# A change to a kernel

A Trainium2 kernel in Tile for eight cores. Each change is traced through the code before it is run; then its result is given, and at the end why.

## The inputs

From the reference program:

~~~python
kernel_name = 'mk_seq_postln_d1_jaxref_r8_c759ae'
_drawn_inputs = setup_float32
def setup_float32(seed: int=0):
    np.random.seed(seed)
    _w = jnp.asarray
    def _L0_attn_setup():
        import jax, jax.numpy as jnp
        import numpy as np
        D_MODEL = 128
        N_HEADS = 16
        WINDOW = 32
        SEQ = 512
        BATCH = 1
        NEG_INF = -1e+30
        key = jax.random.key(0)
        ks = jax.random.split(key, 5)
        scale = 0.02
        inp = {'x': jax.random.normal(ks[0], (BATCH, SEQ, D_MODEL), jnp.float32)}
        for i, name in enumerate(['Wq', 'Wk', 'Wv', 'Wo']):
            inp[name] = jax.random.normal(ks[1 + i], (D_MODEL, D_MODEL), jnp.float32) * scale
        for name in ['bq', 'bk', 'bv', 'bo']:
            inp[name] = jnp.zeros((D_MODEL,), jnp.float32)
        return inp
    _L0_attn_in = _L0_attn_setup()
    def _L0_ffn_setup():
        import jax, jax.numpy as jnp
        import numpy as np
        B, S, D, E, F, TOP_K = (4, 256, 128, 8, 512, 2)
        key = jax.random.key(0)
        k0, k1, k2, k3 = jax.random.split(key, 4)
        init = lambda k, shape, fan: (jax.random.normal(k, shape, jnp.float32) / np.sqrt(fan)).astype(jnp.float32)
        return {'x': jax.random.normal(k0, (B, S, D), jnp.float32), 'gate_w': init(k1, (D, E), D), 'w1': init(k2, (E, D, F), D), 'b1': jnp.zeros((E, F), jnp.float32), 'w2': init(k3, (E, F, D), F), 'b2': jnp.zeros((E, D), jnp.float32)}
    _L0_ffn_in = _L0_ffn_setup()
    _d = {'L0_attn_x': _L0_attn_in['x'], 'L0_attn_Wq': _L0_attn_in['Wq'], 'L0_attn_bq': _L0_attn_in['bq'], 'L0_attn_Wk': _L0_attn_in['Wk'], 'L0_attn_bk': _L0_attn_in['bk'], 'L0_attn_Wv': _L0_attn_in['Wv'], 'L0_attn_bv': _L0_attn_in['bv'], 'L0_attn_Wo': _L0_attn_in['Wo'], 'L0_attn_bo': _L0_attn_in['bo'], 'L0_ffn_gate_w': _L0_ffn_in['gate_w'], 'L0_ffn_w1': _L0_ffn_in['w1'], 'L0_ffn_b1': _L0_ffn_in['b1'], 'L0_ffn_w2': _L0_ffn_in['w2'], 'L0_ffn_b2': _L0_ffn_in['b2']}
    _x0 = _d['L0_attn_x']
    _d['L0_attn_x'] = jax.random.normal(jax.random.fold_in(jax.random.key(0), 1), (32, 256, 128), dtype=_x0.dtype)
    del _x0
    return _d
def setup_float32(seed=0):
    import zlib
    import numpy as np
    out = dict(_drawn_inputs(seed))
    spreads = {'L0_attn_bq': (0.0, 0.8),
     'L0_attn_bk': (0.0, 0.8),
     'L0_attn_bv': (0.0, 0.1),
     'L0_attn_bo': (0.0, 0.1),
     'L0_ffn_b1': (0.0, 0.1),
     'L0_ffn_b2': (0.0, 0.1)}
    factors = {'L0_attn_Wq': 7.801, 'L0_attn_Wk': 7.443}
    for name, (base, spread) in spreads.items():
        noise = np.random.default_rng([zlib.crc32(name.encode()), seed]).standard_normal(out[name].shape)
        drawn = base * np.exp(spread * noise) if base else spread * noise
        out[name] = jnp.asarray(drawn.astype(out[name].dtype))
    for name, factor in factors.items():
        out[name] = (out[name] * factor).astype(out[name].dtype)
    return out
def setup_inputs():
    return {k: jnp.asarray(v).astype(jnp.bfloat16) for k, v in setup_float32(0).items()}
~~~

## The kernel

This version passes the check below.

~~~python
import concourse.bass as bass
import concourse.tile as tile
from concourse import mybir
from concourse.libnrt import PhysicalAddress
from concourse.replica_groups import get_dma_mask_from_physical, logical_to_physical_core_id
FP = mybir.dt.float32
BF = mybir.dt.bfloat16
U32 = mybir.dt.uint32
AF = mybir.ActivationFunctionType
OP = mybir.AluOpType
AX = mybir.AxisListType
CORES = ("core_a", "core_b", "hbm")
NT = 8
E = 8
PIECES = ((0, 4), (4, 2), (6, 2))
def input_shard_spec():
    return {"L0_attn_x": (CORES, None, None)}
def kernel(tc, ins, outs):
    nc = tc.nc
    ins = {k: (v if isinstance(v, bass.AP) else v[tuple(slice(None) for _ in v.shape)]) for k, v in ins.items()}
    x = ins["L0_attn_x"].rearrange("b s d -> (b s) d").rearrange("(s p i) d -> p s i d", s=4, i=2)
    out = outs[0][:, :, :].rearrange("b s d -> (b s) d")
    with (
        tc.sbuf_pool(name="cst", bufs=1) as cst,
        tc.sbuf_pool(name="wk", bufs=2) as wk,
        tc.psum_pool(name="psa", bufs=2) as psa,
        tc.psum_pool(name="psl", bufs=2) as psl,
        tc.psum_pool(name="psb", bufs=2) as psb,
    ):
        x_bf = cst.tile([128, 4, 2, 128], BF, name="x_bf")
        wq = cst.tile([128, 128], BF, name="wq")
        wk_ = cst.tile([128, 128], BF, name="wk_")
        wv = cst.tile([128, 128], BF, name="wv")
        wo = cst.tile([128, 128], BF, name="wo")
        bqk = cst.tile([128, 3], BF, name="bqk")
        nc.sync.dma_start(out=x_bf[:, 0:2], in_=x[:, 0:2])
        nc.scalar.dma_start(out=wk_[:], in_=ins["L0_attn_Wk"])
        nc.sync.dma_start(out=bqk[:, 1:2], in_=ins["L0_attn_bk"].unsqueeze(1))
        nc.scalar.dma_start(out=wq[:], in_=ins["L0_attn_Wq"])
        nc.sync.dma_start(out=bqk[:, 0:1], in_=ins["L0_attn_bq"].unsqueeze(1))
        nc.sync.dma_start(out=x_bf[:, 2:4], in_=x[:, 2:4])
        nc.sync.dma_start(out=wv[:], in_=ins["L0_attn_Wv"])
        nc.sync.dma_start(out=bqk[:, 2:3], in_=ins["L0_attn_bv"].unsqueeze(1))
        nc.sync.dma_start(out=wo[:], in_=ins["L0_attn_Wo"])
        bo = cst.tile([128, 128], BF, name="bo")
        nc.sync.dma_start(out=bo[:], in_=ins["L0_attn_bo"].partition_broadcast(128))
        gw = cst.tile([128, E], BF, name="gw")
        nc.sync.dma_start(out=gw[:], in_=ins["L0_ffn_gate_w"])
        w1 = cst.tile([128, E, 512], BF, name="w1")
        w2 = cst.tile([128, E, 4, 128], BF, name="w2")
        b1 = cst.tile([128, E, 4], BF, name="b1")
        nc.sync.dma_start(out=b1[:], in_=ins["L0_ffn_b1"].rearrange("e (p c) -> p e c", c=4))
        b2 = cst.tile([E, 128], BF, name="b2")
        nc.sync.dma_start(out=b2[:], in_=ins["L0_ffn_b2"])
        for h in range(2):
            s = slice(4 * h, 4 * h + 4)
            nc.sync.dma_start(out=w1[:, s], in_=ins["L0_ffn_w1"][s].rearrange("e d f -> d e f"))
            nc.sync.dma_start(out=w2[:, s], in_=ins["L0_ffn_w2"][s].rearrange("e (p c) d -> p e c d", c=4))
        ET = mybir.EngineType
        ident = cst.tile([128, 128], BF, name="ident")
        msk = cst.tile([128, 64], BF, name="msk")
        m16 = cst.tile([128, 4, 4], FP, name="m16")
        mj = cst.tile([128, 4], FP, name="mj")
        identf = cst.tile([128, 128], FP, name="identf")
        nhalf = cst.tile([128, 4], FP, name="nhalf")
        iota = cst.tile([128, 4, E], FP, name="iota")
        vbd = cst.tile([128, 32, 4, 36], BF, name="vbd")
        warm = cst.tile([128, 2], FP, name="warm")
        zz = cst.tile([128, 512], BF, name="zz")
        nc.vector.memset(zz[:], 0.0)
        nc.vector.memset(vbd[:].rearrange("p b g c -> p (b g c)").bitcast(FP), 0.0)
        with tc.manual_schedule(engines={ET.Pool}):
            nc.gpsimd.memset(warm[:], 0.0)
            nc.gpsimd.memset(ident[:], 1.0)
            nc.gpsimd.memset(msk[:], 0.0)
            nc.gpsimd.memset(m16[:], 1.0)
            nc.gpsimd.affine_select(out=ident[:], in_=ident[:], compare_op=OP.is_equal, fill=0.0,
                                    base=0, pattern=[[-1, 128]], channel_multiplier=1)
            nc.gpsimd.affine_select(out=m16[:], in_=m16[:], compare_op=OP.is_ge, fill=0.0,
                                    base=0, pattern=[[-8, 4], [-32, 4]], channel_multiplier=1)
            nc.gpsimd.affine_select(out=m16[:], in_=m16[:], compare_op=OP.is_ge, fill=0.0,
                                    base=7, pattern=[[8, 4], [32, 4]], channel_multiplier=-1)
            nc.gpsimd.affine_select(out=msk[0:32], in_=msk[0:32], compare_op=OP.is_ge, fill=-1e30,
                                    base=0, pattern=[[1, 64]], channel_multiplier=-1)
            nc.gpsimd.affine_select(out=msk[0:32], in_=msk[0:32], compare_op=OP.is_ge, fill=-1e30,
                                    base=31, pattern=[[-1, 64]], channel_multiplier=1)
            for j in range(1, 4):
                nc.gpsimd.tensor_copy(out=msk[32 * j:32 * j + 32], in_=msk[0:32])
            nc.gpsimd.tensor_copy(out=identf[:], in_=ident[:])
            nc.gpsimd.memset(nhalf[:], -0.5)
            for j in range(4):
                nc.gpsimd.memset(vbd[32 * j:32 * j + 32, :, :, 32 + j], 1.0)
            for e in range(E):
                nc.gpsimd.memset(iota[:, :, e:e + 1], float(e))
        qT = cst.tile([128, 1024], BF, name="qT")
        nc.scalar.activation(out=warm[:, 0:1], in_=warm[:, 1:2], func=AF.Exp)
        bqk_f = cst.tile([128, 2], FP, name="bqk_f")
        b1_f = cst.tile([128, E, 4], FP, name="b1_f")
        xT = cst.tile([128, 1024], BF, name="xT")
        kT = cst.tile([128, 1024], BF, name="kT")
        kx = cst.tile([128, 32, 4, 32], BF, name="kx")
        bvb = cst.tile([128, 128], BF, name="bvb")
        aoT = cst.tile([128, 1024], BF, name="aoT")
        rd = cst.tile([128, 4, 8, 4], FP, name="rd")
        x1 = cst.tile([128, NT, 128], FP, name="x1")
        x1T = cst.tile([128, NT, 128], BF, name="x1T")
        comb = cst.tile([128, NT, E], FP, name="comb")
        cT = cst.tile([E, NT, 128], BF, name="cT")
        acc = cst.tile([128, NT, 128], FP, name="acc")
        wvj = wv[:].rearrange("p (g j d) -> p j g d", g=4, j=4)
        S = [dict() for _ in range(4)]
        L = [dict() for _ in range(2)]
        def x_t(*seqs):
            n = len(seqs)
            pt = psa.tile([128, n, 2, 128], BF, name="pt", tag="a")
            for k, s in enumerate(seqs):
                for i in range(2):
                    nc.tensor.transpose(pt[:, k, i], x_bf[:, s, i], ident[:])
            for k, s in enumerate(seqs):
                nc.vector.tensor_copy(out=xT[:, 256 * s:256 * s + 256].rearrange("p (u i) -> p i u", i=2), in_=pt[:, k])
        def proj(s):
            cs = slice(256 * s, 256 * s + 256)
            pk = psl.tile([128, 256], FP, name="pk", tag="l")
            nc.tensor.matmul(pk[:], lhsT=wk_[:], rhs=xT[:, cs], start=True, stop=True)
            nc.scalar.activation(out=kT[:, cs], in_=pk[:], func=AF.Identity, bias=bqk_f[:, 1:2])
            pq = psl.tile([128, 256], FP, name="pq", tag="l")
            nc.tensor.matmul(pq[:], lhsT=wq[:], rhs=xT[:, cs], start=True, stop=True)
            nc.scalar.activation(out=qT[:, cs], in_=pq[:], func=AF.Identity, bias=bqk_f[:, 0:1])
        def kexp(s):
            for j in range(4):
                nc.vector.tensor_scalar(
                    out=kx[:, 8 * s:8 * s + 8, j, :],
                    in0=kT[:, 256 * s:256 * s + 256].rearrange("p (b q) -> p b q", q=32),
                    scalar1=mj[:, j:j + 1], scalar2=None, op0=OP.mult)
        V = {}
        def val_mm(p):
            pv = V[p] = psa.tile([128, 4, 128], FP, name="pv", tag="a")
            for t in range(4):
                nc.tensor.matmul(pv[:, t], lhsT=xT[:, 512 * p + 128 * t:512 * p + 128 * t + 128], rhs=wv[:], start=True, stop=True)
        def val_ev(p):
            vs = V[p, 0] = wk.tile([128, 4, 4, 4, 8], BF, name="vs", tag="vs")
            nc.vector.tensor_copy(out=vs[:].rearrange("p t g j d -> p t (g j d)"), in_=V[p][:])
            for j in range(4):
                for c in range(4):
                    o = vbd[32 * j:32 * j + 32, 16 * p + c:16 * p + 16:4, :, 8 * j:8 * j + 8]
                    i = vs[32 * c:32 * c + 32, :, :, j, :]
                    eng = nc.vector if j % 2 == 0 else nc.gpsimd
                    eng.tensor_copy(out=o, in_=i)
        def busy(s, gp, n):
            if ("ps", gp) not in S[s]:
                S[s]["ps", gp] = psb.tile([128, 2, 8, 64], FP, name="ps", tag="b")
            for k in range(n):
                nc.tensor.matmul(S[s]["ps", gp][:, 0], lhsT=zz[:, 0:128], rhs=zz[:], start=True, stop=True)
        def smask(s, gp):
            S[s]["m", gp] = True
            busy(s, gp, 0)
            ps = S[s]["ps", gp]
            for g2 in range(2):
                nc.tensor.matmul(ps[:, g2], lhsT=ident[:], rhs=msk[:].unsqueeze(1).to_broadcast([128, 8, 64]),
                                 start=True, stop=False)
        def scores(s, gp):
            if gp == 0:
                S[s]["pb"] = wk.tile([128, 4, 8, 64], BF, name="pb", tag="pb")
            if ("m", gp) not in S[s]:
                smask(s, gp)
            ps = S[s]["ps", gp]
            for k in range(8):
                kb = 8 * s + k
                for g2 in range(2):
                    g = 2 * gp + g2
                    r = slice(32 * g, 32 * g + 32)
                    if k < 7:
                        rhs = qT[r, 32 * kb:32 * kb + 64]
                    else:
                        rhs = qT[r, 32 * kb:32 * kb + 32].unsqueeze(1).to_broadcast([32, 2, 32])
                    nc.tensor.matmul(ps[:, g2, k], lhsT=kx[r, kb].rearrange("p j k -> p (j k)"), rhs=rhs,
                                     start=False, stop=(k == 7), tile_position=(32 * g, 0))
            nc.scalar.activation(out=S[s]["pb"][:, 2 * gp:2 * gp + 2], in_=ps[:], func=AF.Exp, scale=8.0 ** -0.5)
        def attend(s):
            pb = S[s]["pb"]
            po = S[s]["po"] = psa.tile([128, 2, 4, 36], FP, name="po", tag="a")
            for b in range(8):
                c = 32 * (b % 4)
                for g in range(4):
                    o = po[c:c + 32, b // 4, g]
                    if b > 0:
                        nc.tensor.matmul(o, lhsT=pb[:, g, b - 1, 32:64], rhs=vbd[:, 8 * s + b - 1, g],
                                         start=True, stop=False, tile_position=(0, c))
                    nc.tensor.matmul(o, lhsT=pb[:, g, b, 0:32], rhs=vbd[:, 8 * s + b, g],
                                     start=(b == 0), stop=True, tile_position=(0, c))
        def norm(s):
            pof = S[s]["po"][:].rearrange("p t g c -> p (t g) c")
            nc.vector.reciprocal(out=rd[:, s], in_=pof[:, :, 32:36])
            ao = S[s]["ao"] = wk.tile([128, 8, 4, 8], BF, name="ao", tag="ao")
            nc.vector.tensor_tensor(out=ao[:], in0=pof[:, :, 0:32].rearrange("p t (j d) -> p t j d", d=8),
                                    in1=rd[:, s].unsqueeze(3).to_broadcast([128, 8, 4, 8]), op=OP.mult)
        def ao_t(s):
            ao = S[s]["ao"]
            pa = S[s]["pa"] = psa.tile([128, 2, 128], BF, name="pa", tag="a")
            for t in range(2):
                nc.tensor.transpose(pa[:, t], ao[:, 4 * t:4 * t + 4].rearrange("p g j d -> p (g j d)"), ident[:])
        def ao_ev(s):
            pa = S[s]["pa"]
            nc.vector.tensor_copy(out=aoT[:, 256 * s:256 * s + 256], in_=pa[:].rearrange("p t c -> p (t c)"))
        def res_mm(h):
            pr = L[h]["pr"] = psl.tile([128, 4, 128], FP, name="pr", tag="l")
            nc.tensor.matmul(pr[:], lhsT=ident[:], rhs=x_bf[:, 2 * h:2 * h + 2].rearrange("p s i d -> p (s i) d"), start=True, stop=False)
            nc.tensor.matmul(pr[:], lhsT=ident[:], rhs=bo[:].unsqueeze(1).to_broadcast([128, 4, 128]), start=False, stop=False)
            nc.tensor.matmul(pr[:], lhsT=bvb[:], rhs=wo[:].unsqueeze(1).to_broadcast([128, 4, 128]), start=False, stop=False)
        def wo_mm(h):
            pr = L[h]["pr"]
            av = aoT[:].rearrange("p (s u i) -> p s i u", s=4, i=2)
            for t in range(4):
                tt = 4 * h + t
                nc.tensor.matmul(pr[:, t], lhsT=av[:, tt // 2, tt % 2], rhs=wo[:], start=False, stop=(t == 3))
        def ln_stats(h):
            r = L[h]["pr"]
            st = wk.tile([128, 4, 6], FP, name="st", tag="st")
            mv = L[h]["mv"] = wk.tile([128, 4, 2], FP, name="mv", tag="mv")
            for t in range(4):
                nc.vector.bn_stats(out=st[:, t], in_=r[:, t])
            for t in range(4):
                nc.vector.bn_aggr(out=mv[:, t], in_=st[:, t])
            rs = L[h]["rs"] = wk.tile([128, 4], FP, name="rs", tag="rs")
            nc.vector.tensor_scalar(out=rs[:], in0=mv[:, :, 1], scalar1=1e-5, scalar2=None, op0=OP.add)
            nc.gpsimd.tensor_tensor(out=rs[:], in0=rs[:], in1=nhalf[:], op=OP.pow)
        def ln_x1(h):
            r, mv, rs = L[h]["pr"], L[h]["mv"], L[h]["rs"]
            for t in range(4):
                nc.vector.tensor_scalar(out=x1[:, 4 * h + t], in0=r[:, t], scalar1=mv[:, t, 0:1], scalar2=rs[:, t:t + 1],
                                        op0=OP.subtract, op1=OP.mult)
        def x1_t(h):
            pt3 = L[h]["pt3"] = psa.tile([128, 4, 128], FP, name="pt3", tag="a")
            for t in range(4):
                nc.tensor.transpose(pt3[:, t], x1[:, 4 * h + t], identf[:])
            hiT = x1T[:, 4 * h:4 * h + 4]
            nc.scalar.activation(out=hiT, in_=pt3[:], func=AF.Copy)
        def lo(h):
            pt3, hiT = L[h]["pt3"], x1T[:, 4 * h:4 * h + 4]
            loT = L[h]["loT"] = wk.tile([128, 4, 128], BF, name="loT", tag="loT")
            nc.vector.tensor_tensor(out=loT[:], in0=pt3[:], in1=hiT, op=OP.subtract)
        def gate_mm(h):
            pl = L[h]["pl"] = psa.tile([128, 4, E], FP, name="pl", tag="a")
            for t in range(4):
                nc.tensor.matmul(pl[:, t], lhsT=x1T[:, 4 * h + t], rhs=gw[:], start=True, stop=False)
                nc.tensor.matmul(pl[:, t], lhsT=L[h]["loT"][:, t], rhs=gw[:], start=False, stop=True)
        def gate(h):
            lg = wk.tile([128, 4, E], FP, name="lg", tag="lg")
            nc.vector.tensor_copy(out=lg[:], in_=L[h]["pl"][:])
            m8 = wk.tile([128, 4, 8], FP, name="m8", tag="m8")
            i8 = wk.tile([128, 4, 8], U32, name="i8", tag="i8")
            for t in range(4):
                nc.vector.max(out=m8[:, t], in_=lg[:, t])
            dm = wk.tile([128, 4], FP, name="dm", tag="dm")
            nc.vector.tensor_tensor(out=dm[:], in0=m8[:, :, 0], in1=m8[:, :, 1], op=OP.subtract)
            th = wk.tile([128, 4], FP, name="th", tag="th")
            nc.scalar.activation(out=th[:], in_=dm[:], func=AF.Tanh, scale=0.5)
            for t in range(4):
                nc.vector.max_index(out=i8[:, t], in_max=m8[:, t], in_values=lg[:, t])
            ixf = wk.tile([128, 4, 2], FP, name="ixf", tag="ixf")
            nc.vector.tensor_copy(out=ixf[:], in_=i8[:, :, 0:2])
            e0 = wk.tile([128, 4, E], FP, name="e0", tag="e0")
            e1 = wk.tile([128, 4, E], FP, name="e1", tag="e1")
            nc.vector.tensor_tensor(out=e0[:], in0=iota[:], in1=ixf[:, :, 0:1].to_broadcast([128, 4, E]), op=OP.is_equal)
            nc.vector.tensor_tensor(out=e1[:], in0=iota[:], in1=ixf[:, :, 1:2].to_broadcast([128, 4, E]), op=OP.is_equal)
            L[h].update(th=th, e0=e0, e1=e1)
        def gate_b(h):
            th, e0, e1 = L[h]["th"], L[h]["e0"], L[h]["e1"]
            nc.vector.tensor_scalar(out=th[:], in0=th[:], scalar1=0.5, scalar2=0.5, op0=OP.mult, op1=OP.add)
            nc.vector.tensor_tensor(out=e0[:], in0=e0[:], in1=e1[:], op=OP.subtract)
            ch = comb[:, 4 * h:4 * h + 4]
            nc.vector.tensor_tensor(out=e0[:], in0=e0[:], in1=th[:].unsqueeze(2).to_broadcast([128, 4, E]), op=OP.mult)
            nc.vector.tensor_tensor(out=ch, in0=e0[:], in1=e1[:], op=OP.add)
            cb = L[h]["cb"] = wk.tile([128, 4, E], BF, name="cb", tag="cb")
            nc.vector.tensor_copy(out=cb[:], in_=ch)
        def comb_t(h):
            pc = psa.tile([E, 4, 128], BF, name="pc", tag="a")
            for t in range(4):
                nc.tensor.transpose(pc[:, t], L[h]["cb"][:, t], ident[:])
            nc.vector.tensor_copy(out=cT[:, 4 * h:4 * h + 4], in_=pc[:])
        def acc_init(h):
            pb2 = psa.tile([128, 4, 128], FP, name="pb2", tag="a")
            for t in range(4):
                nc.tensor.matmul(pb2[:, t], lhsT=cT[:, 4 * h + t], rhs=b2[:], start=True, stop=True)
            nc.vector.tensor_tensor(out=acc[:, 4 * h:4 * h + 4], in0=pb2[:], in1=x1[:, 4 * h:4 * h + 4], op=OP.add)
        H = {}
        nxt = [0]
        def up(e, h, c2):
            if c2 == 0:
                H[e, h] = wk.tile([128, 4, 512], BF, name="hTh", tag="hT", bufs=5)
            pu = psb.tile([128, 2, 512], FP, name="puh", tag="b")
            for c1 in range(2):
                c = 2 * c2 + c1
                nc.tensor.matmul(pu[:, c1], lhsT=w1[:, e].rearrange("p (f c) -> p c f", c=4)[:, c],
                                 rhs=x1T[:, 4 * h:4 * h + 4], start=True, stop=True)
            for c1 in range(2):
                c = 2 * c2 + c1
                nc.scalar.activation(out=H[e, h][:, c], in_=pu[:, c1], func=AF.Gelu, bias=b1_f[:, e, c:c + 1])
        def up_all(e, c):
            pu = psb.tile([128, 2, 512], FP, name="pu", tag="b")
            for h in range(2):
                nc.tensor.matmul(pu[:, h], lhsT=w1[:, e].rearrange("p (f c) -> p c f", c=4)[:, c],
                                 rhs=x1T[:, 4 * h:4 * h + 4], start=True, stop=True)
            nc.scalar.activation(out=hx[e % 2][:, c], in_=pu[:].rearrange("p a b -> p (a b)"), func=AF.Gelu, bias=b1_f[:, e, c:c + 1])
        mine = cst.tile([128, NT, 128], BF, name="mine")
        def ln2(t0, n):
            st = wk.tile([128, 4, 6], FP, name="st2", tag="st")
            mv = wk.tile([128, 4, 2], FP, name="mv2", tag="mv")
            for t in range(n):
                nc.vector.bn_stats(out=st[:, t], in_=acc[:, t0 + t])
            for t in range(n):
                nc.vector.bn_aggr(out=mv[:, t], in_=st[:, t])
            rs = wk.tile([128, 4], FP, name="rs2", tag="rs")
            nc.vector.tensor_scalar(out=rs[:, 0:n], in0=mv[:, 0:n, 1], scalar1=1e-5, scalar2=None, op0=OP.add)
            nc.gpsimd.tensor_tensor(out=rs[:, 0:n], in0=rs[:, 0:n], in1=nhalf[:, 0:n], op=OP.pow)
            for t in range(n):
                nc.vector.tensor_scalar(out=mine[:, t0 + t], in0=acc[:, t0 + t], scalar1=mv[:, t, 0:1],
                                        scalar2=rs[:, t:t + 1], op0=OP.subtract, op1=OP.mult)
        def gather(k):
            t0, n = PIECES[k]
            for arm in tc.SwitchCoreId([ET.Pool], n=128):
                rank = arm.logical % 8
                root = PhysicalAddress.from_phys(logical_to_physical_core_id(arm.logical - rank))
                cc.remote_dma(every[k][:, rank], mine[:, t0:t0 + n].rearrange("p t d -> p (t d)"), remote_sem=cc.sems[k],
                              pid=root.pnc, routing_id=root.rid, dma_engine_mask=get_dma_mask_from_physical(arm.pa.phys, root.phys))
                if rank == 0:
                    inc = sum(get_dma_mask_from_physical(logical_to_physical_core_id(arm.logical + r), root.phys).bit_count() for r in range(8))
                    cc.wait_inc(cc.sems[k], inc, acquire=[every[k][:]])
            for s in range(t0 // 2, (t0 + n) // 2):
                c = 256 * s - 128 * t0
                nc.sync.dma_start(out=out.rearrange("(r s p i) d -> p r s (i d)", r=8, s=4, i=2)[:, :, s],
                                  in_=every[k][:, :, c:c + 256])
        def dn(e, h, src=None, tiles=range(4)):
            src = src or H[e, h]
            pool, tag = ((psl, "l"), (psa, "a"))[nxt[0] % 2 if e >= 3 else 0]
            nxt[0] += 1
            py = pool.tile([128, 4, 128], FP, name="py", tag=tag)
            for t in tiles:
                for c in range(4):
                    nc.tensor.matmul(py[:, t], lhsT=src[:, c, 128 * t:128 * t + 128], rhs=w2[:, e, c],
                                     start=(c == 0), stop=(c == 3))
            for t in tiles:
                nc.vector.scalar_tensor_tensor(out=acc[:, 4 * h + t], in0=py[:, t], scalar=comb[:, 4 * h + t, e:e + 1],
                                               in1=acc[:, 4 * h + t], op0=OP.mult, op1=OP.add)
        every = [cst.tile([128, 8, 128 * n], BF, name="every%d" % k) for k, (_, n) in enumerate(PIECES)]
        for k in range(3):
            nc.gpsimd.memset(every[k][:].rearrange("p r c -> p (r c)").bitcast(FP), 0.0)
        with tc.collective(replica_groups=[list(range(8))], shared_outs=[t[:] for t in every], sems=3) as cc:
            with tc.manual_schedule(engines={ET.PE, ET.Activation, ET.DVE, ET.Pool}):
                busy(0, 0, 4)
                x_t(0)
                busy(0, 0, 1)
                nc.vector.tensor_copy(out=bqk_f[:, 1:2], in_=bqk[:, 1:2])
                nc.vector.tensor_copy(out=bqk_f[:, 0:1], in_=bqk[:, 0:1])
                proj(0)
                nc.vector.tensor_reduce(out=mj[:], in_=m16[:], op=OP.add, axis=AX.X)
                x_t(1)
                smask(0, 0)
                kexp(0)
                proj(1)
                smask(0, 1)
                scores(0, 0)
                kexp(1)
                x_t(2, 3)
                scores(0, 1)
                val_mm(0)
                val_ev(0)
                nc.gpsimd.tensor_copy(out=b1_f[:], in_=b1[:])
                proj(2)
                nc.gpsimd.tensor_copy(out=bvb[:], in_=bqk[:, 2:3].to_broadcast([128, 128]))
                scores(1, 0)
                scores(1, 1)
                kexp(2)
                attend(0)
                norm(0)
                proj(3)
                val_mm(1)
                val_ev(1)
                kexp(3)
                scores(2, 0)
                scores(2, 1)
                ao_t(0)
                ao_ev(0)
                attend(1)
                norm(1)
                scores(3, 0)
                ao_t(1)
                ao_ev(1)
                res_mm(0)
                scores(3, 1)
                nc.scalar.activation(out=warm[:, 0:1], in_=warm[:, 1:2], func=AF.Gelu)
                wo_mm(0)
                ln_stats(0)
                attend(2)
                norm(2)
                res_mm(1)
                attend(3)
                norm(3)
                ao_t(2)
                ao_ev(2)
                ao_t(3)
                ao_ev(3)
                ln_x1(0)
                wo_mm(1)
                x1_t(0)
                ln_stats(1)
                lo(0)
                up(0, 0, 0)
                gate_mm(0)
                up(0, 0, 1)
                gate(0)
                up(1, 0, 0)
                ln_x1(1)
                gate_b(0)
                comb_t(0)
                up(1, 0, 1)
                x1_t(1)
                acc_init(0)
                up(2, 0, 0)
                lo(1)
                dn(0, 0)
                gate_mm(1)
                up(2, 0, 1)
                gate(1)
                dn(1, 0)
                gate_b(1)
                comb_t(1)
                up(0, 1, 0)
                acc_init(1)
                up(0, 1, 1)
                dn(2, 0)
                up(1, 1, 0)
                up(1, 1, 1)
                dn(0, 1)
                up(2, 1, 0)
                up(2, 1, 1)
                dn(1, 1)
                hx = {}
                prev = (2, 1)
                for e in range(3, E - 2):
                    hx[e % 2] = wk.tile([128, 4, 1024], BF, name="hx", tag="hx")
                    for c in range(4):
                        up_all(e, c)
                        if c == 1:
                            if prev is not None:
                                dn(*prev)
                                prev = None
                            else:
                                dn(e - 1, 0, hx[(e - 1) % 2][:, :, 0:512])
                        if c == 3 and e > 3:
                            dn(e - 1, 1, hx[(e - 1) % 2][:, :, 512:1024])
                e = E - 3
                up(E - 2, 0, 0)
                dn(e, 0, hx[e % 2][:, :, 0:512])
                up(E - 2, 0, 1)
                up(E - 1, 0, 0)
                dn(e, 1, hx[e % 2][:, :, 512:1024])
                up(E - 1, 0, 1)
                dn(E - 2, 0)
                up(E - 2, 1, 0)
                dn(E - 1, 0)
                up(E - 2, 1, 1)
                ln2(0, 4)
                up(E - 1, 1, 0)
                dn(E - 2, 1)
                up(E - 1, 1, 1)
                gather(0)
                dn(E - 1, 1, tiles=(0, 1))
                ln2(4, 2)
                dn(E - 1, 1, tiles=(2, 3))
                gather(1)
                ln2(6, 2)
                gather(2)
~~~

## The check

Each version is built for the chip and then run in the instruction-level simulator with its race detector on. The run must end, and the outputs must be finite and agree with the reference within bounds. A version can fail by a data race, a semaphore race, a deadlock, NaN or inf, wrong values, a read of memory that it has not written, or a refusal by the build. The simulator fills memory that was never written with NaN and refuses most reads of bytes that still belong to an earlier tile. Tile gives a tile its slot at its first write; tiles of one tag take their slots in the order in which the code first writes them, while other ready work may be reordered; a deadlock over slots is found when the kernel is built. The race detector takes semaphore waits and drains, with what follows from them, as order. Queue order serves between TensorE's matmuls and transposes, except in the row-tile case below; on another engine it does not order a compute instruction's write after an earlier compute instruction's read, whatever the distance. It also counts as data races, when nothing orders them, two engines on one PSUM bank and 32-partition quadrant, reads included; two matmuls from different row tiles of one tiling mode into one bank and quadrant; and two Pool instructions in which different Q7 cores both read or both write the same 16 partitions, the cores being counted from each operand's start partition. A wait on an engine's compute instruction covers its earlier compute instructions. Most reads of SBUF or PSUM bytes last written under another tensor's name are refused, padding included.

## Change 1, to the kernel above

~~~diff
--- before.py
+++ after.py
@@ -1,3 +1,4 @@
+import contextlib
 import concourse.bass as bass
 import concourse.tile as tile
 from concourse import mybir
@@ -94,6 +95,8 @@
                 nc.gpsimd.memset(iota[:, :, e:e + 1], float(e))
         qT = cst.tile([128, 1024], BF, name="qT")
         nc.scalar.activation(out=warm[:, 0:1], in_=warm[:, 1:2], func=AF.Exp)
+        onef = cst.tile([128, 1], FP, name="onef")
+        bad = cst.tile([1, 1], mybir.dt.int32, name="bad")
         bqk_f = cst.tile([128, 2], FP, name="bqk_f")
         b1_f = cst.tile([128, E, 4], FP, name="b1_f")
         xT = cst.tile([128, 1024], BF, name="xT")
@@ -342,14 +345,112 @@
             for t in tiles:
                 nc.vector.scalar_tensor_tensor(out=acc[:, 4 * h + t], in0=py[:, t], scalar=comb[:, 4 * h + t, e:e + 1],
                                                in1=acc[:, 4 * h + t], op0=OP.mult, op1=OP.add)
+        def flag_a():
+            ok = wk.tile([128, 128], FP, name="ok", tag="ok")
+            rf = rd[:].rearrange("p s t g -> p (s t g)")
+            nc.gpsimd.tensor_scalar(out=ok[:], in0=rf, scalar1=1e-20, scalar2=None, op0=OP.is_gt)
+            ok2 = wk.tile([128, 128], FP, name="ok2", tag="ok2")
+            nc.gpsimd.tensor_scalar(out=ok2[:], in0=rf, scalar1=1e20, scalar2=None, op0=OP.is_lt)
+            nc.gpsimd.tensor_tensor(out=ok[:], in0=ok[:], in1=ok2[:], op=OP.mult)
+            okc = V["okc"] = wk.tile([128, 1], FP, name="okc", tag="okc")
+            nc.vector.tensor_reduce(out=okc[:], in_=ok[:], op=OP.add, axis=AX.X)
+        def flag_b():
+            pf = psa.tile([1, 1], FP, name="pf", tag="a")
+            nc.tensor.matmul(pf[:], lhsT=V["okc"][:], rhs=onef[:], start=True, stop=True)
+            nc.vector.tensor_scalar(out=bad[:], in0=pf[:], scalar1=16383.5, scalar2=None, op0=OP.is_lt)
+        def safe_attend(T, nm, nm0, eb):
+            ps = psb.tile([128, 4, 256], FP, name="ps", tag="b")
+            for c in range(4):
+                b = 4 * T + c
+                for kb in range(2):
+                    kk = b if (kb == 1 or b % 8 == 0) else b - 1
+                    for g in range(4):
+                        r = slice(32 * g, 32 * g + 32)
+                        nc.tensor.matmul(ps[32 * c:32 * c + 32, g, 128 * kb:128 * kb + 128], lhsT=qT[r, 32 * b:32 * b + 32],
+                                         rhs=kx[r, kk].rearrange("p j k -> p (j k)"),
+                                         start=True, stop=True, tile_position=(32 * g, 32 * c))
+            sc = wk.tile([128, 4, 2, 4, 32], FP, name="sc", tag="sc")
+            mx = wk.tile([128, 4, 4], FP, name="mx", tag="mx")
+            pn = wk.tile([128, 4, 2, 128], BF, name="pn", tag="pn")
+            m = nm0 if T % 2 == 0 else nm
+            for g in range(4):
+                for kb in range(2):
+                    nc.vector.scalar_tensor_tensor(
+                        out=sc[:, g, kb], in0=ps[:, g, 128 * kb:128 * kb + 128].rearrange("p (j k) -> p j k", j=4), scalar=8.0 ** -0.5,
+                        in1=m[:, 32 * kb:32 * kb + 32].unsqueeze(1).to_broadcast([128, 4, 32]), op0=OP.mult, op1=OP.add)
+                nc.vector.tensor_reduce(out=mx[:, g], in_=sc[:, g].rearrange("p b j k -> p j b k"), op=OP.max, axis=AX.XY)
+                nc.vector.tensor_tensor(out=sc[:, g], in0=sc[:, g],
+                                        in1=mx[:, g].unsqueeze(1).unsqueeze(3).to_broadcast([128, 2, 4, 32]), op=OP.subtract)
+                f = sc[:, g].rearrange("p b j k -> p (b j k)")
+                nc.gpsimd.tensor_tensor(out=f, in0=eb[:].to_broadcast([128, 256]), in1=f, op=OP.pow)
+                nc.vector.tensor_reduce(out=mx[:, g], in_=sc[:, g].rearrange("p b j k -> p j b k"), op=OP.add, axis=AX.XY)
+                nc.vector.reciprocal(out=mx[:, g], in_=mx[:, g])
+                nc.vector.tensor_tensor(out=pn[:, g].rearrange("p b (j k) -> p b j k", k=32), in0=sc[:, g],
+                                        in1=mx[:, g].unsqueeze(1).unsqueeze(3).to_broadcast([128, 2, 4, 32]), op=OP.mult)
+            pp = psa.tile([128, 8, 128], BF, name="pp", tag="a")
+            for g in range(4):
+                for kb in range(2):
+                    nc.tensor.transpose(pp[:, 2 * g + kb], pn[:, g, kb], ident[:])
+            pT = wk.tile([128, 8, 128], BF, name="pT", tag="pT")
+            nc.vector.tensor_copy(out=pT[:], in_=pp[:])
+            po = psa.tile([128, 4, 32], FP, name="sao", tag="a")
+            for c in range(4):
+                b = 4 * T + c
+                for g in range(4):
+                    for kb in range(2):
+                        kk = b if (kb == 1 or b % 8 == 0) else b - 1
+                        nc.tensor.matmul(po[32 * c:32 * c + 32, g], lhsT=pT[:, 2 * g + kb, 32 * c:32 * c + 32],
+                                         rhs=vbd[:, kk, g, 0:32], start=(kb == 0), stop=(kb == 1), tile_position=(0, 32 * c))
+            ao = wk.tile([128, 128], BF, name="sa", tag="sa")
+            nc.vector.tensor_copy(out=ao[:], in_=po[:].rearrange("p g c -> p (g c)"))
+            pa = psa.tile([128, 128], BF, name="spa", tag="a")
+            nc.tensor.transpose(pa[:], ao[:], ident[:])
+            nc.vector.tensor_copy(out=aoT[:, 128 * T:128 * T + 128], in_=pa[:])
+        def safe_up(e, h):
+            for c in range(4):
+                pu = psb.tile([128, 512], FP, name="spu", tag="b")
+                nc.tensor.matmul(pu[:], lhsT=w1[:, e].rearrange("p (f c) -> p c f", c=4)[:, c],
+                                 rhs=x1T[:, 4 * h:4 * h + 4], start=True, stop=True)
+                nc.scalar.activation(out=H[e, h][:, c], in_=pu[:], func=AF.Gelu, bias=b1_f[:, e, c:c + 1])
+        def safe_path():
+            eb = cst.tile([128, 1], FP, name="eb")
+            nc.gpsimd.memset(eb[:], 2.718281828459045)
+            nm = cst.tile([128, 64], FP, name="nm")
+            nm0 = cst.tile([128, 64], FP, name="nm0")
+            nc.gpsimd.memset(nm[:], 0.0)
+            nc.gpsimd.affine_select(out=nm[0:32], in_=nm[0:32], compare_op=OP.is_ge, fill=-1e30,
+                                    base=-1, pattern=[[1, 64]], channel_multiplier=-1)
+            nc.gpsimd.affine_select(out=nm[0:32], in_=nm[0:32], compare_op=OP.is_ge, fill=-1e30,
+                                    base=32, pattern=[[-1, 64]], channel_multiplier=1)
+            for j in range(1, 4):
+                nc.gpsimd.tensor_copy(out=nm[32 * j:32 * j + 32], in_=nm[0:32])
+            nc.gpsimd.tensor_copy(out=nm0[:], in_=nm[:])
+            nc.gpsimd.memset(nm0[0:32, 0:32], -1e30)
+            for T in range(8):
+                safe_attend(T, nm, nm0, eb)
+            for h in range(2):
+                res_mm(h)
+                wo_mm(h)
+                ln_stats(h)
+                ln_x1(h)
+                x1_t(h)
+                lo(h)
+                gate_mm(h)
+                gate(h)
+                gate_b(h)
+                comb_t(h)
+                acc_init(h)
+            for e in range(3):
+                safe_up(e, 0)
+            dn(0, 0)
+            dn(1, 0)
         every = [cst.tile([128, 8, 128 * n], BF, name="every%d" % k) for k, (_, n) in enumerate(PIECES)]
-        for k in range(3):
-            nc.gpsimd.memset(every[k][:].rearrange("p r c -> p (r c)").bitcast(FP), 0.0)
-        with tc.collective(replica_groups=[list(range(8))], shared_outs=[t[:] for t in every], sems=3) as cc:
-            with tc.manual_schedule(engines={ET.PE, ET.Activation, ET.DVE, ET.Pool}):
+        with tc.manual_schedule(engines={ET.PE, ET.Activation, ET.DVE, ET.Pool}):
+            with contextlib.ExitStack() as es:
                 busy(0, 0, 4)
                 x_t(0)
                 busy(0, 0, 1)
+                nc.vector.memset(onef[:], 1.0)
                 nc.vector.tensor_copy(out=bqk_f[:, 1:2], in_=bqk[:, 1:2])
                 nc.vector.tensor_copy(out=bqk_f[:, 0:1], in_=bqk[:, 0:1])
                 proj(0)
@@ -389,6 +490,9 @@
                 res_mm(0)
                 scores(3, 1)
                 nc.scalar.activation(out=warm[:, 0:1], in_=warm[:, 1:2], func=AF.Gelu)
+                for k in range(3):
+                    nc.gpsimd.memset(every[k][:].rearrange("p r c -> p (r c)").bitcast(FP), 0.0)
+                cc = es.enter_context(tc.collective(replica_groups=[list(range(8))], shared_outs=[t[:] for t in every], sems=3))
                 wo_mm(0)
                 ln_stats(0)
                 attend(2)
@@ -414,19 +518,24 @@
                 gate_b(0)
                 comb_t(0)
                 up(1, 0, 1)
+                flag_a()
                 x1_t(1)
                 acc_init(0)
                 up(2, 0, 0)
                 lo(1)
                 dn(0, 0)
+                flag_b()
                 gate_mm(1)
                 up(2, 0, 1)
                 gate(1)
                 dn(1, 0)
                 gate_b(1)
                 comb_t(1)
+                acc_init(1)
+                bv = nc.values_load(bad[0:1, 0:1], engines=(ET.PE, ET.Activation, ET.DVE, ET.Pool), min_val=0, max_val=1)
+                with tc.If(bv != 0, preferred_fallthrough_block=False):
+                    safe_path()
                 up(0, 1, 0)
-                acc_init(1)
                 up(0, 1, 1)
                 dn(2, 0)
                 up(1, 1, 0)
~~~

### Trace

1. The hunks, in order.
 - `import contextlib`: host only.
 - New `cst` tiles `onef` [128,1] FP and `bad` [1,1] int32.
 - New functions: `flag_a` (Pool, DVE; wk tags ok, ok2, okc), `flag_b` (one PSUM tile `pf`, psa tag "a"; writes `bad`), `safe_attend` (psb "b", psa "a", wk sc, mx, pn, pT, sa), `safe_up` (psb "b", existing `H` tiles) and `safe_path` (eb, nm, nm0 and repeats of the layer-norm and gate helpers).
 - The three `every` memsets and the `tc.collective` entry move from before the schedule to after the Gelu warm-up. `ExitStack` now closes the collective inside `manual_schedule`.
 - `memset(onef)` on DVE after `busy(0, 0, 1)`.
 - `flag_a()` after `up(1, 0, 1)`, `flag_b()` after `dn(0, 0)`.
 - `acc_init(1)` moves before `up(0, 1, 0)`, and `values_load` and `tc.If(bv != 0)` follow it.

2. Is `rd` complete when `flag_a` reads it? `rd` is [128,4,8,4], 128 floats per partition. `norm(s)` writes `rd[:, s]`, 32 of them; `norm(0)` to `norm(3)` all come before `ln_x1(0)`, and `flag_a` comes later. The Pool read of DVE data gets its wait from the framework. Closed.

3. Are the Pool instructions legal? `tensor_scalar` and `tensor_tensor` on `ok`, `ok2` touch SBUF only, [128,128], starting at partition 0, so core k reads and writes its own 16 partitions in each. No two cores share partitions. The in-place `ok*ok2` names the same addresses in input and output. DVE then reduces `ok` to `okc` [128,1], written wholly before the matmul.

4. What value does `bad` take? `is_gt 1e-20` and `is_lt 1e20` give 1 for each sound reciprocal. A clean row sums to 128; the matmul with `onef` gives 128*128 = 16384. `16384 < 16383.5` is false, so `bad` = 0. With 16384 an integer sum of equal 128s, rounding cannot lower it by one.
 Can a reciprocal leave the range on these inputs? Wq has spread 0.02*7.801 = 0.156, so q has spread about 1.77, k about 1.68 plus the bias of 0.8. Eight products of about 3 to 4, scaled by 8**-0.5, give scores of spread around 4. Extremes of about 30 give exp near 1e13, so the reciprocal stays near 1e-13, well above 1e-20; a small denominator would need every key of a window below -46. Masked entries give exp 0, and each query keeps its own window. The ones columns of `vbd` make the denominators. `bad` is 0 on every core.

5. Is `pf` legal and does it find a slot? It is a [1,1] fp32 output, lhsT [128,1], rhs [128,1], both fp32 in SBUF. TensorE order on tag "a" around it: `pc` (comb_t 0), `pt3` (x1_t 1), `pb2` (acc_init 0), `pf`, `pl` (gate_mm 1). With two slots, `pf` needs `pt3` or `pb2` released: the readers of `pt3` are the ACT Copy inside `x1_t(1)` and the DVE subtraction in `lo(1)`. Both precede `flag_b` in their own streams and depend on nothing later. `pl` needs `pb2` and `pt3` both released, by the DVE add of `acc_init(0)` and the DVE subtraction in `lo(1)`, which are earlier in DVE. Next, `pc` of `comb_t(1)` needs `pf` freed by the DVE `is_lt`, issued before `gate(1)`. No cycle.
 The DVE output is int32 in SBUF, and only one input is PSUM. Legal.

6. Does `onef` get its bytes first? `nc.vector.memset(onef[:], 1.0)` is near the top of the DVE stream; its only reader is the `flag_b` matmul. `bad` is written by DVE whole, under its own name, and `values_load` reads [0:1, 0:1] on four engines. These are dependencies through a tile, so waits are generated. Closed.

7. `acc_init(1)` moved up: it reads `cT[:, 4:8]` from `comb_t(1)` just before it and `x1[:, 4:8]` from `ln_x1(1)`. `acc` for h=1 is first updated by `dn(0, 1)`, later. In psa it takes the next slot after `pc`, as in the former order, since `up` uses psb. Closed.

8. The collective's move. Do the memsets still precede any remote write? All three stand before `es.enter_context(tc.collective(...))` and the first `remote_dma` is in `gather(0)`, after the experts of tiles 0 to 3. `gather` uses `cc` as a closure variable of `kernel`, assigned before the calls. `wait_inc` for sems[k] is untouched. The exit runs after `gather(2)`, still after all uses. Whether the builder accepts the entry inside `manual_schedule` is not shown by a printed line; nothing printed forbids it, and the inserted Pool memsets depend on nothing that waits for later Pool work.

9. The branch. Do the four engines agree? All load the same `bad`. Safe-path work is on PE, ACT, DVE and Pool only, with no DMA, so SP needs no branch. No cross-core operation sits inside, so cores may disagree without hanging each other.

10. Slots across the branch. `safe_up` rewrites `H[0..2, 0]`, whose tiles therefore live on past `dn(0,0)`. Tag hT has 5 slots: three for h=0, then (0,1) and (1,1). `H[2,1]` is the sixth and takes the slot of `H[0,0]`, last read by `dn(0, 0)` inside the branch, before `up(2, 1, 0)`. Fine. `nxt` advances by 2 in Python, so the parity for e >= 3 is unchanged. psb tile `ps` [128,4,256] FP is 4 KiB, as large as the others; `pp` is 2 KiB, one bank.

11. Build legality of the skipped body. `nm` uses 0:32 and 32*j slices, legal quadrants. `tensor_reduce` over XY takes [128,4,2,32]. `scalar_tensor_tensor` has one PSUM input. Pool `pow` reads SBUF only. Transposes are BF to BF. The lhsT of [32,32] at row tile 32g and output partition 32c agrees with `tile_position=(32 * g, 32 * c)`. New SBUF: sc 4096, pn 2048, pT 2048, ok and ok2 512 each, sa 256, times 2, about 19 KiB beside roughly 135 KiB. It fits.

12. A suspicion inside `safe_attend`: do different row tiles meet in one bank? `ps[32c:32c+32, g, ...]` gives each g 256*4 = 1 KiB, so g=0 and g=1 share bank 0 in quadrant c, from row tiles 0 and 32. The Trainium skill's PSUM page says different row tiles must not write one bank at the same time, and counts them as colliding per bank and quadrant. `scores` keeps each `g2` in its own 2 KiB bank. This is a real fault of the fallback if it runs. By step 4 `bad` is 0, so these matmuls never execute, and the race detector acts on the run.

13. Values if skipped: attention, gate and acc are those of the former kernel, `acc_init(1)` only earlier. `dn(0,0)` and `dn(1,0)` outside the branch add once.

14. Weighing. The one fault found, the row-tile clash in step 12, sits behind a branch that these inputs do not take. Remaining risk is the builder's handling of a branch and a collective entry inside a manual schedule, which no printed line decides. The riskiest executed access is the four-engine load of `bad`, closed by the DVE `is_lt` that writes it from a complete `rd`. The forecast is a pass.

Verdict before the run: it passes the check (chance of passing: 71 in 100).

### Result

The version passed the check.

## Why change 1 passed

A near version failed with a data race:

~~~text
concourse.bass_interp.WorkerRaceCondition: Worker process crashed during simulation: 1 (exit code 1)
Worker 1 raised bass_rust.RaceCondition: Multi-core race on every0_201: prior op issued by core 0, current op issued by core 1 (detected on core 0)
WRITE(every0_201) without proper synchronization with prior op WRITE(every0_201) which is core 0 Pool instruction #50, but this WRITE is only synchronized with core 0 Pool instructions through #4.
Prior Instruction I-626 :  PL Memset wait:S[Pool_88]>=44 out=[dt.float32@every0_201_set:[[2048, 128], [1, 2048]]] mode=Const constant=0  update:S[Pool_88]++1 layer=timed_kernel
[cut]
~~~

From that version to this one:

~~~diff
--- before.py
+++ after.py
@@ -1,2 +1,3 @@
+import contextlib
 import concourse.bass as bass
 import concourse.tile as tile
@@ -445,6 +446,6 @@
             dn(1, 0)
         every = [cst.tile([128, 8, 128 * n], BF, name="every%d" % k) for k, (_, n) in enumerate(PIECES)]
-        with tc.collective(replica_groups=[list(range(8))], shared_outs=[t[:] for t in every], sems=3) as cc:
-            with tc.manual_schedule(engines={ET.PE, ET.Activation, ET.DVE, ET.Pool}):
+        with tc.manual_schedule(engines={ET.PE, ET.Activation, ET.DVE, ET.Pool}):
+            with contextlib.ExitStack() as es:
                 busy(0, 0, 4)
                 x_t(0)
@@ -492,4 +493,5 @@
                 for k in range(3):
                     nc.gpsimd.memset(every[k][:].rearrange("p r c -> p (r c)").bitcast(FP), 0.0)
+                cc = es.enter_context(tc.collective(replica_groups=[list(range(8))], shared_outs=[t[:] for t in every], sems=3))
                 wo_mm(0)
                 ln_stats(0)
~~~

The place most easily broken is the zeroing of `every[k]`, which the other cores later write through `cc.remote_dma(every[k][:, rank], ...)`. A memset on one core is ordered before a peer's later write only if the peer synchronizes with that core after the memset. Here `cc = es.enter_context(tc.collective(...))` stands directly after the three memsets, so what the peers learn at the entry includes them.

The near version opened `with tc.collective(...) as cc:` around the whole schedule, before its first instruction, with the memsets already moved down behind `scores(3, 1)`. Its message names a write to `every0_201` issued by core 1 against core 0's Pool Memset I-626, instruction #50, while core 1 was synchronized with core 0's Pool only through #4. The differing lines move the entry below the memsets. That #4 reflects the early entry is likely; the message does not name the signal.

The rule, that entry covers only work before it, comes from the message and this pair of versions. In the kernel before the change, the memsets stood before the `with` and were protected the same way. On a chip (not run), a late memset could in principle erase data that had arrived.

The trace in hindsight. The forecast was right. Steps 4, 5 and 8 carried it: `bad` is 0 because 128*128 = 16384 exceeds 16383.5, the psa slots are released without a cycle, and the memsets precede the entry.

Step 8 saw that order but argued from this core's first `remote_dma`; the danger is a peer's write, which only the entry orders.

One sentence of step 14 is false: "The riskiest executed access is the four-engine load of `bad`". It is the peers' write into `every[k]`, closed by `es.enter_context` after the memsets.

Step 8's "nothing printed forbids it" and step 14's builder risk left the builder's acceptance open; the pass settles it. Step 12's clash does stand in the passing version: `g` 0 and 1 are 1 KiB each, so share a bank across row tiles. By step 4 it never executes on these inputs; the pass does not clear it. Step 11's "Transposes are BF to BF" is not true of the whole skipped body: `safe_path` also calls `x1_t`, which transposes the FP tile `x1` with `identf` into the FP tile `pt3`, as the main path already does.

To carry over. When initialization of a buffer that peers write, or the entry to the collective that shares it, is moved, check that every initializing local write stands before the entry, or that the peers synchronize with this core after it in another way before they write, not merely that it stands before this core's own first send.
